# A change to a kernel

A Trainium2 kernel in raw Bass. Each change is traced through the code before it is run; then its result is given, and at the end why.

## The inputs

From the reference program:

~~~python
kernel_name = 'mk_seq_postln_d1_jaxref_r8_f10c4a'
~~~

The reference program's inputs, by name, type and shape:

~~~text
L0_attn_hidden_states: float32 [2, 512, 512]
L0_attn_Wq: float32 [512, 4096]
L0_attn_bq: float32 [4096]
L0_attn_Wk: float32 [512, 4096]
L0_attn_bk: float32 [4096]
L0_attn_Wv: float32 [512, 4096]
L0_attn_bv: float32 [4096]
L0_attn_Wo: float32 [4096, 512]
L0_attn_bo: float32 [512]
L0_attn_gq: float32 [4096]
L0_attn_gk: float32 [4096]
L0_ffn_gate_w: float32 [1376, 512]
L0_ffn_up_w: float32 [1376, 512]
L0_ffn_down_w: float32 [512, 1376]
L0_ffn_gate_a: float32 [16, 512]
L0_ffn_gate_b: float32 [1376, 16]
L0_ffn_up_a: float32 [16, 512]
L0_ffn_up_b: float32 [1376, 16]
L0_ffn_down_a: float32 [16, 1376]
L0_ffn_down_b: float32 [512, 16]
~~~

## The kernel

This version passes the check below. Parts that the changes do not touch are left out, as marked.

~~~python
import concourse.bass as bass
from concourse import mybir
from contextlib import ExitStack
F32 = mybir.dt.float32
F32R = mybir.dt.float32r
ALU = mybir.AluOpType
ACT = mybir.ActivationFunctionType
AX = mybir.AxisListType
P = 128
NB, S, D = 2, 512, 512
HEADS, DH = 32, 128
INNER = HEADS * DH
FF, RANK = 1376, 16
KC = D // P
TC = S // P
PAIRS = HEADS // 2
W2 = 2 * DH
RMS_EPS, LN_EPS = 1e-6, 1e-5
FLOAT_MIN = -3.4028234e38
GROUPS = FF // W2
REST = FF - GROUPS * W2
FC = GROUPS * 2 + 1
FIRST = ((0, 0), (1, 0), (0, 1), (1, 1))
LK = 80
def layer_kernel(nc, xT, x, wq, wk, wv, wo, bq, bk, bv, bo, gq, gk,
                 gate_w, up_w, down_w, lora_a, lora_b, x1_dram, out):
    ctx = ExitStack()
    with ctx:
        def sem(name):
            return ctx.enter_context(nc.semaphore(name))
        O_BANK = (4, 7)
        bank = [ctx.enter_context(nc.psum_tensor(f"bank{i}", [P, 512], F32)) for i in range(8)]
        def const(name, shape):
            return ctx.enter_context(nc.sbuf_tensor(name, shape, F32))
        ident = const("ident", [P, P])
        bq_c = const("bq_c", [P, HEADS])
        bk_c = const("bk_c", [P, HEADS])
        bv_c = const("bv_c", [P, HEADS])
# ... lines 39 to 44 stand in the diff
        row_max = const("row_max", [P, 8])
        neg_max = const("neg_max", [P, 8])
        carrier = const("carrier", [P, 8])
        row_sum = const("row_sum", [P, 8])
        inv_sum = const("inv_sum", [P, 8])
        ln_stats = const("ln_stats", [P, TC, 6])
        ln_mv = const("ln_mv", [P, TC, 2])
        ln_rstd = const("ln_rstd", [P, TC])
        with ExitStack() as region:
            def sa(name, shape, dt=F32):
                return region.enter_context(nc.sbuf_tensor(name, shape, dt))
# ... lines 56 to 58 left out
            slots = sa("slots", [P, 8, S])
# ... lines 60 to 71 left out
        with ExitStack() as region:
            def sf(name, shape, dt=F32):
                return region.enter_context(nc.sbuf_tensor(name, shape, dt))
            x1_rows = sf("x1_rows", [P, 4, D])
# ... lines 76 to 85 left out
            wd = sf("wd", [P, FC, D])
            wd_hi = sf("wd_hi", [P, 2, D], F32R)
            wd_lo = sf("wd_lo", [P, 2, D], F32R)
            hid_hi = sf("hid_hi", [P, FC, NB * S], F32R)
            hid_lo = sf("hid_lo", [P, FC, NB * S], F32R)
            act_f = sf("act_f", [P, 2, S])
        la_f = x1_rows[:, 0:3, :]
        def f(ap):
            return ap.bitcast(F32)
        const_in = sem("const_in")
# ... lines 96 to 101 stand in the diff
        xT_ready = sem("xT_ready")
        w_in = [sem(f"w_in{i}") for i in range(2)]
        w_hi_ready = [sem(f"w_hi_ready{i}") for i in range(2)]
# ... lines 105 to 110 left out
        rms_sum = sem("rms_sum")
        rms_step = sem("rms_step")
        rk_spread = sem("rk_spread")
        rk_ready = sem("rk_ready")
        qk_hi_ready = sem("qk_hi_ready")
        k_ready = sem("k_ready")
        q_ready = sem("q_ready")
# ... lines 118 to 124 stand in the diff
        pT_done = sem("pT_done")
        pT_hi_ready = sem("pT_hi_ready")
        pT_ready = sem("pT_ready")
# ... lines 128 to 131 left out
        v_ready = sem("v_ready")
# ... lines 133 to 135 left out
        res_in = sem("res_in")
        res_ready = sem("res_ready")
        merged = sem("merged")
# ... lines 139 to 145 stand in the diff
        x1_out = [sem(f"x1_out{i}") for i in range(NB)]
        la_in = sem("la_in")
        lora_zero = sem("lora_zero")
# ... lines 149 to 156 left out
        x1_in = [sem(f"x1_in{i}") for i in range(4)]
        x1T_done = sem("x1T_done")
        x1T_hi_ready = sem("x1T_hi_ready")
        x1T_ready = sem("x1T_ready")
        gate_done = sem("gate_done")
        up_done = sem("up_done")
        silu_done = sem("silu_done")
        h_done = sem("h_done")
# ... lines 165 to 171 stand in the diff
        USES = (2 * PAIRS + PAIRS // 2, PAIRS + PAIRS // 2)
        def use0(b, phase):
            return b * USES[0] + {"project": 0, "attend": PAIRS, "merge": 2 * PAIRS}[phase]
        def use1(b, phase):
            return b * USES[1] + {"project": 0, "merge": PAIRS}[phase]
        def free_wd(eng, n):
            if n % FC == FC - 1:
# ... lines 179 to 194 stand in the diff
        block = ctx.enter_context(nc.Block())
        @block.sync
        def _(sp):
# ... lines 198 to 201 left out
            def load_w(i, use, src):
                sp.wait_ge(w_ready[i], use)
                sp.dma_start(w_stage[i][:, :, :], src).then_inc(w_in[i], 16)
# ... lines 205 to 207 left out
            def load_wo(b, p):
                for i, use in ((0, use0(b, "merge") + p), (1, use1(b, "merge") + p)):
                    sp.wait_ge(w_ready[i], use)
# ... lines 211 to 221 left out
            def load_x1(n):
                sp.dma_start(x1_rows[:, n % 4, :], x1_v[:, n, :]).then_inc(x1_in[n % 4], 16)
# ... lines 224 to 228 left out
            for b in range(NB):
# ... lines 230 to 241 left out
                sp.dma_start(bo_rows[:, :], bo.partition_broadcast(P)).then_inc(res_in, 16)
                if b == NB - 1:
                    sp.wait_ge(lora_zero, 2)
                    for r in range(3):
                        sp.dma_start(la_f[32 * r:32 * r + RANK, :, :], lora_a).then_inc(la_in, 16)
                    load_gu(0, W2)
                    sp.wait_ge(la_ready, 2)
                    sp.wait_ge(x1_out[0], 16 * TC)
                    for n in range(TC):
                        load_x1(n)
                with sp.Fori(1, PAIRS // 2) as p:
                    load_wo(b, p)
# ... lines 254 to 263 stand in the diff
            with sp.Fori(2, GROUPS) as g:
                sp.wait_ge(gu_ready, 4 * g)
                load_gu(g, W2)
# ... lines 267 to 275 stand in the diff
            for i in range(4):
                sp.wait_ge(out_done[i], 32)
        @block.gpsimd
        def _(pool):
            pool.sem_inc(sq_added, 2)
# ... lines 281 to 286 stand in the diff
            for b in range(NB):
                h0 = HEADS * b
                pool.wait_ge(xT_ready, KC * (b + 1))
                pool.memset(slots[:, 4:6, :], 0.0).then_inc(acc_zero, 1)
# ... lines 291 to 293 left out
                with pool.Fori(0, PAIRS) as p:
                    for u in range(4):
# ... lines 296 to 299 left out
                        nc.gpsimd.tensor_tensor(acc, acc, slots[:, 6 + u % 2, :], ALU.add).then_inc(sq_added, 1)
                def k_low(h, hh):
                    pool.wait_ge(qk_hi_ready, 2 * h + 1)
                    nc.gpsimd.tensor_tensor(qk_lo[:, 1, :], ks[:, hh, :], f(qk_hi[:, 1, :]), ALU.subtract)\
                        .then_inc(k_ready, 1)
                def neg_maxima(h, e, c):
                    s = TC * e + c
                    pool.wait_ge(s_free, TC * h + c + 3)
# ... lines 308 to 314 stand in the diff
                with pool.Fori(0, PAIRS - 1) as p:
                    for e in range(2):
                        hh = 2 * p + e
                        for c in range(TC):
                            neg_maxima(h0 + hh + 1, 1 - e, c)
                            if e == 0 and c < 2:
                                pool.wait_ge(w_hi_ready[0], 2 * (use0(b, "attend") + p + 1) + c + 1)
# ... lines 322 to 345 left out
                for c in range(TC):
                    pool.wait_ge(ln_done, TC * b + c + 1)
                    pool.dma_start(x1_dram[(TC * b + c) * P:(TC * b + c + 1) * P, :], slots[:, c, :])\
                        .then_inc(x1_out[b], 16)
            def hid_low(n, par, j, b, rows):
                pool.wait_ge(h_hi_ready, n + 1)
                nc.gpsimd.tensor_tensor(hid_lo[0:rows, j, b * S:(b + 1) * S], act_f[0:rows, par, :],
                                        f(hid_hi[0:rows, j, b * S:(b + 1) * S]), ALU.subtract).then_inc(h_ready, 1)
            for n, (j, b) in enumerate(FIRST):
                hid_low(n, n % 2, j, b, P)
            with pool.Fori(1, GROUPS) as g:
                for jj in range(2):
                    for b in range(NB):
# ... lines 359 to 364 stand in the diff
            act.sem_inc(o_free, 2)
            def split_xT(b):
                act.wait_ge(x_in, 16 * (b + 1))
                for k in range(KC):
                    nc.scalar.activation(xT_hi[:, k, :], slots[:, 4 + k, :], ACT.Copy).then_inc(xT_hi_ready, 1)
# ... lines 370 to 376 stand in the diff
                for i in range(2):
                    nc.scalar.activation(gu_hi[jj][i][:, :, 0:w], gu_stage[i][:, :, jj * P:jj * P + w], ACT.Copy)\
# ... lines 379 to 381 left out
            for b in range(NB):
                h0 = HEADS * b
                act.wait_ge(xT_ready, KC * (b + 1))
                with act.Fori(0, PAIRS) as p:
                    for u in range(4):
                        unit = 4 * (b * PAIRS + p) + u
                        hh = 2 * p + u % 2
# ... lines 389 to 391 left out
                        nc.scalar.activation(slots[:, 6 + u % 2, :], src, ACT.Square,
                                             bias=(bq_c, bk_c)[u // 2][:, bass.ds(hh, 1)]).then_inc(squared, 1)
                        if u < 2:
                            nc.scalar.activation(qs[:, hh, :], src, ACT.Identity, bias=bqg[:, bass.ds(hh, 1)],
                                                 scale=gqk[:, bass.ds(hh, 1)]).then_inc(proj_free, 1)
# ... lines 397 to 401 left out
                def exps(h, e, c):
                    s = TC * e + c
                    act.wait_ge(max_ready, TC * h + c + 1)
                    nc.scalar.activation(slots[:, s, :], slots[:, s, :], ACT.Exp, bias=neg_max[:, s:s + 1],
                                         scale=rq[:, c:c + 1], accum_out=row_sum[:, s:s + 1]).then_inc(exp_done, 1)
                def pT_high(h, j):
                    act.wait_ge(pT_done, TC * h + j + 1)
                    act.wait_ge(pT_used, TC * h + j + 1)
                    nc.scalar.activation(pT_hi[:, j % 2, :], bank[2 + j % 2][:, :], ACT.Copy).then_inc(pT_hi_ready, 1)
                def v_high(pair, half):
                    act.wait_ge(v_done, 2 * pair + half + 1)
                    if half == 0:
                        act.wait_ge(pT_used, TC * 2 * pair + 2)
                    nc.scalar.activation(v_hi[:, 2 * half:2 * half + 2, :],
                                         bank[5 + half][:, :].rearrange("p (c n) -> p c n", c=2),
                                         ACT.Copy).then_inc(v_hi_ready, 1)
                def store_o(h, e, hh):
                    act.wait_ge(pT_used, TC * h + TC + 2)
                    nc.scalar.activation(qs[:, hh, :], bank[O_BANK[e]][:, :], ACT.Identity,
                                         bias=bv_c[:, bass.ds(hh, 1)]).then_inc(o_free, 1)
                act.wait_ge(proj_free, 4 * PAIRS * (b + 1) + 4)
                if b:
# ... lines 424 to 432 stand in the diff
                for c in range(TC - 1):
                    exps(h0, 0, c)
                act.wait_ge(s_done, TC * (h0 + 1))
                qk_high(1, 0)
                exps(h0, 0, TC - 1)
                qk_high(1, 1)
                v_high(PAIRS * b, 1)
                def head_step(hh, e, last):
                    h = h0 + hh
                    more = not (last and e)
                    pT_high(h, 0)
                    pT_high(h, 1)
                    if more:
                        exps(h + 1, 1 - e, 0)
                    pT_high(h, 2)
                    if more:
                        exps(h + 1, 1 - e, 1)
                    pT_high(h, 3)
                    if more:
                        exps(h + 1, 1 - e, 2)
                    if not last:
                        act.wait_ge(s_done, TC * (h + 2))
                        qk_high(hh + 2, 0)
                    if more:
                        exps(h + 1, 1 - e, 3)
                    if not last:
                        qk_high(hh + 2, 1)
                    store_o(h, e, hh)
# ... lines 461 to 467 left out
                def oT_high(hh):
                    for e in range(2):
                        act.wait_ge(oT_used, (HEADS - 1) * b + hh + e + 1)
                        nc.scalar.activation(qk_hi[:, e, :], qs[:, hh + e, :], ACT.Copy).then_inc(oT_hi_ready, 1)
                act.wait_ge(o_free, HEADS * (b + 1) + 2)
# ... lines 473 to 479 left out
                    for n in range(TC):
                        x1T_high(n)
# ... lines 482 to 489 stand in the diff
                nc.scalar.activation(act_f[0:rows, par, :], bank[4 + 2 * par][0:rows, :], ACT.Silu).then_inc(silu_done, 1)
                act.wait_ge(h_done, n + 3)
# ... lines 492 to 501 stand in the diff
            act.wait_ge(up_done, 4)
            gu_high(1, 1, P)
            with act.Fori(1, GROUPS - 1) as g:
                for jj in range(2):
                    for b in range(NB):
                        hidden(4 * g + 2 * jj + b, b, 2 * g + jj, b, P)
                    act.wait_ge(up_done, 4 * g + 2 * jj + 2)
# ... lines 509 to 516 left out
            def wd_high(b, j):
                rows = P if j < FC - 1 else REST
# ... lines 519 to 534 left out
        def _(dve):
# ... lines 536 to 552 left out
            def split_xT(b):
                for k in range(KC):
                    dve.wait_ge(xT_hi_ready, KC * b + k + 1)
                    nc.vector.tensor_tensor(xT_lo[:, k, :], slots[:, 4 + k, :], f(xT_hi[:, k, :]), ALU.subtract)\
                        .then_inc(xT_ready, 1)
            def split_lora(t, t_f, block_lo, w, count, done):
# ... lines 559 to 561 left out
                nc.vector.tensor_tensor(t[r, :, 0:w], t_f[r, :, 0:w], f(t[r, :, 0:w]), ALU.subtract).then_inc(done, 1)
            def x1T_low(n):
# ... lines 564 to 570 stand in the diff
                for i in range(2):
                    for half in range(2):
                        dve.wait_ge(fold_done, 6 * g + 2 * i + half + 1)
                        part = gu_stage[i][:, 2 * half:2 * half + 2, 0:w]
                        src = bank[first_bank + 2 * i + half][:, :].rearrange("p (k n) -> p k n", k=2)[:, :, 0:w]
                        nc.vector.tensor_tensor(part, src, part, ALU.add).then_inc(w_eff, 1)
            def fold_down(g, jj, rows):
                dve.wait_ge(fold_done, 6 * g + 5 + jj)
                part = wd[0:rows, bass.ds(2 * g + jj, 1), :].rearrange("p a n -> p (a n)")
                nc.vector.tensor_tensor(part, bank[jj][0:rows, :], part, ALU.add).then_inc(w_eff, 1)
            def gu_low(g, jj, w):
                for i in range(2):
                    dve.wait_ge(gu_hi_ready, 4 * g + 2 * jj + i + 1)
# ... lines 584 to 590 stand in the diff
                    else:
# ... lines 592 to 613 stand in the diff
            nc.vector.tensor_tensor(bqg[:, :], bq_c[:, :], gqk[:, :], ALU.mult).then_inc(bias_ready, 1)
            split_xT(0)
            for b in range(NB):
                h0 = HEADS * b
                if b:
                    dve.wait_ge(merged, TC * b)
# ... lines 620 to 623 left out
                with dve.Fori(1, PAIRS) as p:
                    for i in range(2):
                        dve.wait_ge(proj_done, 4 * (PAIRS * b + p) - 2 + 2 * i)
                        split_slab(i, (use0, use1)[i](b, "project") + p)
                dve.wait_ge(proj_done, 4 * PAIRS * (b + 1) - 2)
                split_slab(0, use0(b, "attend"))
                def q_low(h, hh):
                    dve.wait_ge(qk_hi_ready, 2 * h + 2)
# ... lines 632 to 643 stand in the diff
                                        ALU.mult).then_inc(rms_step, 1)
                nc.vector.tensor_scalar(neg_rq[:, :], rms[:, 0:TC], -(DH ** -0.5), None, ALU.mult)
                nc.vector.tensor_scalar(rq[:, :], rms[:, 0:TC], DH ** -0.5, None, ALU.mult).then_inc(rms_step, 1)
                def scale_scores(h, e, c):
# ... lines 648 to 650 left out
                    nc.vector.tensor_tensor_reduce(
                        out=slots[:, s, :], in0=bank[c % 2][:, :], in1=rk_rows[:, :], scale=1.0, scalar=FLOAT_MIN,
                        op0=ALU.mult, op1=ALU.max, accum_out=row_max[:, s:s + 1]).then_inc(s_free, 1)
                def normalise(h, e, half):
                    s = TC * e + 2 * half
                    dve.wait_ge(exp_done, TC * h + 2 * half + 2)
                    nc.vector.reciprocal(inv_sum[:, s:s + 2], row_sum[:, s:s + 2]).then_inc(inv_ready, 1)
                    dve.wait_ge(inv_ready, 2 * h + half + 1)
                    for c in range(2):
                        nc.vector.tensor_scalar(slots[:, s + c, :], slots[:, s + c, :], inv_sum[:, s + c:s + c + 1],
                                                None, ALU.mult).then_inc(p_ready, 1)
                def pT_low(h, j):
                    dve.wait_ge(pT_hi_ready, TC * h + j + 1)
                    nc.vector.tensor_tensor(pT_lo[:, j % 2, :], bank[2 + j % 2][:, :], f(pT_hi[:, j % 2, :]),
                                            ALU.subtract).then_inc(pT_ready, 1)
                def v_low(pair, half):
                    dve.wait_ge(v_hi_ready, 2 * pair + half + 1)
                    rows = slice(2 * half, 2 * half + 2)
                    nc.vector.tensor_tensor(v_lo[:, rows, :], bank[5 + half][:, :].rearrange("p (c n) -> p c n", c=2),
# ... lines 670 to 677 stand in the diff
                    scale_scores(h0, 0, c)
# ... lines 679 to 696 stand in the diff
                        w_high(0, 1)
                    pT_low(h, 2)
                    if more:
                        scale_scores(h + 1, 1 - e, 2)
                    pT_low(h, 3)
                    if more:
                        scale_scores(h + 1, 1 - e, 3)
                        normalise(h + 1, 1 - e, 0)
                        normalise(h + 1, 1 - e, 1)
# ... lines 706 to 717 stand in the diff
                    split_xT(1)
                else:
# ... lines 720 to 728 left out
                with dve.Fori(1, PAIRS // 2) as p:
                    for i in range(2):
                        dve.wait_ge(oT_used, (HEADS - 1) * b + 4 * p + 2 * i)
                        split_slab(i, (use0, use1)[i](b, "merge") + p)
            norm_rows(slots, TC, TC, 0, merged, res_ready)
            def hidden(n, par, rows):
                dve.wait_ge(silu_done, n + 1)
# ... lines 736 to 764 stand in the diff
                fold_down(g + 1, 0, P)
# ... lines 766 to 796 stand in the diff
            pe.sem_inc(oT_used, 2)
            def mm3(dst, a, b_, first, last):
                nc.tensor.matmul(dst, a[0], b_[0], start=first, stop=False)
# ... lines 800 to 809 stand in the diff
                for i in range(2):
                    for half in range(2):
                        for k in range(2):
                            kc = 2 * half + k
                            last = nc.tensor.matmul(
                                bank[first_bank + 2 * i + half][:, k * W2:k * W2 + w],
                                la[0:LK, i, kc * P:(kc + 1) * P], lb[0:LK, i, 0:w], start=True, stop=True)
                        last.then_inc(fold_done, 1)
            def fold_down(jj, rows):
                nc.tensor.matmul(bank[jj][0:rows, :], lb[0:LK, 2, jj * P:jj * P + rows], la[0:LK, 2, :],
                                 start=True, stop=True).then_inc(fold_done, 1)
            pe.wait_ge(xT_ready, KC)
            for b in range(NB):
                h0 = HEADS * b
# ... lines 824 to 827 left out
                with pe.Fori(0, PAIRS) as p:
                    for u in range(4):
# ... lines 830 to 834 left out
                        for k in range(KC):
                            cols = slice(e * DH, (e + 1) * DH)
                            last = mm3(bank[4 + u][:, :], (w_hi[i][:, k, cols], w_lo[i][:, k, cols]),
                                       (xT_hi[:, k, :], xT_lo[:, k, :]), k == 0, k == KC - 1)
                        last.then_inc(proj_done, 1)
                def values(half, c, use=None):
                    at = (2 * half + c) * P
# ... lines 842 to 849 left out
                    for k in range(KC):
                        last = nc.tensor.matmul(dst, xT_hi[:, k, at:at + P], w_lo[0][:, k, :], start=False,
# ... lines 852 to 861 left out
                def transpose_p(h, e, j):
# ... lines 863 to 865 left out
                    for c in range(TC):
                        last = nc.tensor.transpose(bank[2 + j % 2][:, c * P:(c + 1) * P],
# ... lines 868 to 876 left out
                def sum_squares(i):
                    for c in range(TC):
                        last = nc.tensor.matmul(bank[3][:, TC * i + c:TC * i + c + 1],
# ... lines 880 to 882 left out
                if b:
                    pe.wait_ge(ln_sum, TC)
# ... lines 885 to 887 left out
                values(0, 0, use0(b, "attend"))
                pe.wait_ge(sq_added, 4 * PAIRS * (b + 1) + 2)
# ... lines 890 to 896 stand in the diff
                values(1, 0)
                scores(h0, 2)
                scores(h0, 3)
# ... lines 900 to 902 left out
                def head_step(h, e, last, pair, first_v, second_v):
                    more = not (last and e)
                    def more_scores(c):
                        if more:
                            scores(h + 1, c)
                    transpose_p(h, e, 0)
                    transpose_p(h, e, 1)
# ... lines 910 to 924 stand in the diff
                    second_v()
                with pe.Fori(0, PAIRS - 1) as p:
                    for e in range(2):
                        pair = PAIRS * b + p
                        def first_v():
                            pe.wait_ge(v_ready, 2 * pair + e + 1)
# ... lines 931 to 934 left out
                def merge_head(hh, m, first, final):
                    i, e = m // 2, m % 2
                    pe.wait_ge(oT_ready, h0 + hh + 1)
                    rhs = [t[:, 2 * e:2 * e + 2, :].rearrange("p k n -> p (k n)") for t in (w_hi[i], w_lo[i])]
                    for c in range(TC):
                        last = mm3(bank[c][:, :], [t[:, e, c * P:(c + 1) * P] for t in (qk_hi, qk_lo)], rhs, first, final)
# ... lines 941 to 949 left out
                pe.wait_ge(s_free, TC * HEADS * (b + 1) + 2)
                pe.wait_ge(pT_ready, TC * HEADS * (b + 1) + 2)
                merge_four(0, True, False)
                if b == NB - 1:
                    pe.wait_ge(la_ready, 2)
                    pe.wait_ge(o_free, HEADS * NB + 2)
                    pe.wait_ge(v_ready, 2 * PAIRS * NB)
                    fold_gu(0, W2, 4)
                    for n in range(TC):
                        if n < 2:
                            pe.wait_ge(w_eff, n + 1)
                        else:
                            pe.wait_ge(x1T_ready, n - 1)
                        transpose_x1(n)
# ... lines 964 to 972 stand in the diff
                                   (gu_hi[jj][i][:, k, 0:rows], gu_lo[jj][i][:, k, 0:rows]),
                                   (x1T_hi[b][:, k, :], x1T_lo[b][:, k, :]), k == 0, k == KC - 1)
# ... lines 975 to 992 stand in the diff
            pe.wait_ge(w_eff, 8)
            fold_down(0, P)
            fold_down(1, P)
            def group(g, next_w, next_down):
                for b in range(NB):
# ... lines 998 to 1003 left out
                for jj, rows in enumerate(next_down):
                    fold_down(jj, rows)
            with pe.Fori(1, GROUPS - 1) as g:
                group(g, W2, (P, P))
            group(GROUPS - 1, REST, (REST,))
# ... lines 1009 to 1031 stand in the diff
    x = i["attn_hidden_states"].reshape(NB * S, D)
    def by_head(v):
        return v.reshape(HEADS, DH).T
# ... lines 1035 to 1056 left out
~~~

## The check

Each version is built for the chip and then run in the instruction-level simulator with its race detector on. The run must end, and the outputs must be finite and agree with the reference within bounds. A version can fail by a data race, a semaphore race, a deadlock, NaN or inf, wrong values, a read of memory that it has not written, or a refusal by the build. The simulator fills memory that was never written with NaN and refuses most reads of bytes that still belong to an earlier tile.

## Change 1, to the kernel above

~~~diff
--- before.py
+++ after.py
@@ -39,6 +39,7 @@
         gqk = const("gqk", [P, HEADS])
         gk_c = const("gk_c", [P, HEADS])
         bqg = const("bqg", [P, HEADS])
+        eps = const("eps", [P, 2])
         rms = const("rms", [P, 2 * TC])
         rq = const("rq", [P, TC])
         neg_rq = const("neg_rq", [P, TC])
@@ -96,6 +97,7 @@
         ident_zero = sem("ident_zero")
         ident_ready = sem("ident_ready")
         ones_ready = sem("ones_ready")
+        eps_ready = sem("eps_ready")
         bias_ready = sem("bias_ready")
         x_in = sem("x_in")
         xT_hi_ready = sem("xT_hi_ready")
@@ -118,7 +120,6 @@
         s_done = sem("s_done")
         s_free = sem("s_free")
         max_ready = sem("max_ready")
-        exp_table = sem("exp_table")
         exp_done = sem("exp_done")
         inv_ready = sem("inv_ready")
         p_ready = sem("p_ready")
@@ -139,7 +140,6 @@
         ln_sum = sem("ln_sum")
         ln_stat = sem("ln_stat")
         ln_mean = sem("ln_mean")
-        ln_var = sem("ln_var")
         ln_sqrt = sem("ln_sqrt")
         ln_inv = sem("ln_inv")
         ln_done = sem("ln_done")
@@ -165,7 +165,7 @@
         h_hi_ready = sem("h_hi_ready")
         h_ready = sem("h_ready")
         wd_hi_ready = sem("wd_hi_ready")
-        wd_ready = sem("wd_ready")
+        wd_ready = [sem(f"wd_ready{b}") for b in range(NB)]
         wd_used = sem("wd_used")
         down_done = sem("down_done")
         out_done = [sem(f"out_done{i}") for i in range(4)]
@@ -179,16 +179,26 @@
                 eng.wait_ge(down_done, TC * (n // FC + 1))
             else:
                 eng.wait_ge(wd_used, (FC - 1) * (n // FC) + n % FC + 1)
+        def ln_root(act, k0, c):
+            act.wait_ge(ln_mean, k0 + c + 1)
+            nc.scalar.activation(ln_rstd[:, c:c + 1], ln_mv[:, c, 1:2], ACT.Sqrt, bias=eps[:, 1:2]).then_inc(ln_sqrt, 1)
         def roots_out(act, b):
             for c in range(TC):
-                act.wait_ge(ln_var, TC * (NB + b) + c + 1)
-                nc.scalar.activation(ln_rstd[:, c:c + 1], ln_rstd[:, c:c + 1], ACT.Sqrt).then_inc(ln_sqrt, 1)
+                ln_root(act, TC * (NB + b), c)
                 if c:
                     store_out(act, b, c - 1)
             store_out(act, b, TC - 1)
         def store_out(act, b, c):
             act.wait_ge(ln_done, TC * (NB + b) + c + 1)
             act.dma_start(out[(TC * b + c) * P:(TC * b + c + 1) * P, :], x1_rows[:, c, :]).then_inc(out_done[c], 16)
+        def wd_low(eng, ops, b, j):
+            rows = P if j < FC - 1 else REST
+            n = FC * b + j
+            eng.wait_ge(wd_hi_ready, n + 1)
+            ops.tensor_tensor(wd_lo[0:rows, n % 2, :], wd[0:rows, j, :], f(wd_hi[0:rows, n % 2, :]),
+                              ALU.subtract).then_inc(wd_ready[b], 1)
+        def x1T_bank(n):
+            return 4 + n % 2 if n < TC else n - TC
         def flat(t, part):
             half = KC * W2 // 2
             return t[:, :, :].rearrange("p k n -> p (k n)")[:, part * half:(part + 1) * half]
@@ -254,10 +264,7 @@
             sp.wait_ge(gu_ready, 4)
             sp.wait_ge(lb_ready, 2)
             load_gu(1, W2)
-            sp.wait_ge(x1_out[1], 16 * TC)
-            sp.wait_ge(x1T_done, TC)
-            for n in range(TC, 2 * TC):
-                load_x1(n)
+            sp.wait_ge(merged, TC * NB)
             sp.dma_start(wd[:, 0:2 * GROUPS, :], down_w[0:GROUPS * W2, :].rearrange("(j p) n -> p j n", p=P))\
                 .then_inc(wd_in, 16)
             sp.dma_start(wd[0:REST, 2 * GROUPS, :], down_w[GROUPS * W2:FF, :]).then_inc(wd_in, 16)
@@ -267,9 +274,7 @@
             sp.wait_ge(gu_ready, 4 * GROUPS)
             sp.wait_ge(lb_ready, 2 * GROUPS)
             load_gu(GROUPS, REST)
-            sp.wait_ge(x1T_done, 2 * TC)
-            for n in range(TC):
-                load_x1(n)
+            sp.wait_ge(x1_out[1], 16 * TC)
             for n in range(TC, 2 * TC):
                 sp.wait_ge(out_done[n % 4], 16)
                 load_x1(n)
@@ -281,6 +286,8 @@
             pool.sem_inc(h_ready, 2)
             pool.memset(ident[:, :], 0.0).then_inc(ident_zero, 1)
             pool.memset(ones, 1.0).then_inc(ones_ready, 1)
+            pool.memset(eps[:, 0:1], RMS_EPS).then_inc(eps_ready, 1)
+            pool.memset(eps[:, 1:2], LN_EPS).then_inc(eps_ready, 1)
             pool.wait_ge(ident_zero, 1)
             pool.affine_select(out=ident[:, :], in_=ident[:, :], compare_op=ALU.not_equal, fill=1.0,
                                base=0, pattern=[[-1, P]], channel_multiplier=1).then_inc(ident_ready, 1)
@@ -308,7 +315,7 @@
                     nc.gpsimd.tensor_tensor(neg_max[:, s:s + 1], row_max[:, s:s + 1], neg_rq[:, c:c + 1],
                                             ALU.mult).then_inc(max_ready, 1)
                 k_low(h0, 0)
-                pool.wait_ge(rms_step, 5 * b + 5)
+                pool.wait_ge(rms_step, 4 * b + 4)
                 for c in range(TC):
                     neg_maxima(h0, 0, c)
                 k_low(h0 + 1, 1)
@@ -359,6 +366,8 @@
                         hid_low(4 * g + 2 * jj + b, b, 2 * g + jj, b, P)
             for b in range(NB):
                 hid_low(4 * GROUPS + b, b, 2 * GROUPS, b, REST)
+            for j in range(FC):
+                wd_low(pool, nc.gpsimd, 1, j)
         @block.scalar
         def _(act):
             act.sem_inc(proj_free, 4)
@@ -370,7 +379,7 @@
             def x1T_high(n):
                 act.wait_ge(x1T_done, n + 1)
                 nc.scalar.activation(x1T_hi[n // TC][:, :, (n % TC) * P:(n % TC + 1) * P],
-                                     bank[4 + n % 2][:, :].rearrange("p (k t) -> p k t", k=KC), ACT.Copy)\
+                                     bank[x1T_bank(n)][:, :].rearrange("p (k t) -> p k t", k=KC), ACT.Copy)\
                     .then_inc(x1T_hi_ready, 1)
             def gu_high(g, jj, w):
                 act.wait_ge(w_eff, 6 * g + 4)
@@ -424,9 +433,11 @@
                     act.wait_ge(merged, TC * b)
                 qk_high(0, 0)
                 qk_high(0, 1)
-                act.wait_ge(rms_step, 5 * b + 1)
-                nc.scalar.activation(rms[:, :], rms[:, :], ACT.Sqrt).then_inc(rms_step, 1)
-                nc.scalar.activation(carrier[:, 0:1], gk_c[:, 0:1], ACT.Exp).then_inc(exp_table, 1)
+                act.wait_ge(rms_sum, b + 1)
+                act.wait_ge(eps_ready, 2)
+                nc.scalar.activation(rms[:, :], bank[3][:, 0:2 * TC], ACT.Sqrt, bias=eps[:, 0:1], scale=1.0 / INNER)\
+                    .then_inc(rms_step, 1)
+                nc.scalar.activation(carrier[:, 0:1], gk_c[:, 0:1], ACT.Exp)
                 v_high(PAIRS * b, 0)
                 act.wait_ge(rk_spread, b + 1)
                 nc.scalar.activation(rk_rows[:, :], bank[2][:, :], ACT.Copy).then_inc(rk_ready, 1)
@@ -482,8 +493,7 @@
                 with act.Fori(2, PAIRS) as p:
                     oT_high(2 * p)
                 for c in range(TC):
-                    act.wait_ge(ln_var, TC * b + c + 1)
-                    nc.scalar.activation(ln_rstd[:, c:c + 1], ln_rstd[:, c:c + 1], ACT.Sqrt).then_inc(ln_sqrt, 1)
+                    ln_root(act, TC * b, c)
             def hidden(n, par, j, b, rows):
                 act.wait_ge(gate_done, n + 1)
                 act.wait_ge(h_ready, n + 1)
@@ -492,10 +502,11 @@
                 nc.scalar.activation(hid_hi[0:rows, j, b * S:(b + 1) * S], act_f[0:rows, par, :], ACT.Copy)\
                     .then_inc(h_hi_ready, 1)
             hidden(0, 0, *FIRST[0], P)
-            hidden(1, 1, *FIRST[1], P)
             for n in range(TC, 2 * TC):
                 x1T_high(n)
+            hidden(1, 1, *FIRST[1], P)
             hidden(2, 0, *FIRST[2], P)
+            act.wait_ge(x1_out[1], 16 * TC)
             act.wait_ge(up_done, 3)
             gu_high(1, 0, P)
             hidden(3, 1, *FIRST[3], P)
@@ -564,7 +575,7 @@
                 dve.wait_ge(x1T_hi_ready, n + 1)
                 at = slice((n % TC) * P, (n % TC + 1) * P)
                 nc.vector.tensor_tensor(x1T_lo[n // TC][:, :, at],
-                                        bank[4 + n % 2][:, :].rearrange("p (k t) -> p k t", k=KC),
+                                        bank[x1T_bank(n)][:, :].rearrange("p (k t) -> p k t", k=KC),
                                         f(x1T_hi[n // TC][:, :, at]), ALU.subtract).then_inc(x1T_ready, 1)
             def fold_gu(g, w, first_bank):
                 dve.wait_ge(gu_in, 80 * (g + 1))
@@ -584,7 +595,7 @@
                     nc.vector.tensor_tensor(gu_lo[jj][i][:, :, 0:w], gu_stage[i][:, :, jj * P:jj * P + w],
                                             f(gu_hi[jj][i][:, :, 0:w]), ALU.subtract).then_inc(gu_ready, 1)
             def norm_rows(rows, n0, k0, src_bank, product, residual, loads=None):
-                for c in range(TC):
+                def add(c):
                     dve.wait_ge(product, n0 + c + 1)
                     if residual is not None:
                         dve.wait_ge(residual, n0 + c + 1)
@@ -592,22 +603,27 @@
                         dve.wait_ge(x1_in[c], 16 * loads)
                     nc.vector.tensor_tensor(rows[:, c, :], bank[src_bank + c][:, :], rows[:, c, :], ALU.add)\
                         .then_inc(ln_sum, 1)
+                def invert(c):
+                    dve.wait_ge(ln_sqrt, k0 + c + 1)
+                    nc.vector.reciprocal(ln_rstd[:, c:c + 1], ln_rstd[:, c:c + 1]).then_inc(ln_inv, 1)
+                def apply(c):
+                    dve.wait_ge(ln_inv, k0 + c + 1)
+                    nc.vector.tensor_scalar(rows[:, c, :], rows[:, c, :], ln_mv[:, c, 0:1], ln_rstd[:, c:c + 1],
+                                            ALU.subtract, ALU.mult).then_inc(ln_done, 1)
+                add(0)
+                for c in range(TC):
+                    if c + 1 < TC:
+                        add(c + 1)
+                    if c:
+                        invert(c - 1)
                     dve.wait_ge(ln_sum, k0 + c + 1)
                     nc.vector.bn_stats(ln_stats[:, c, :], rows[:, c, :]).then_inc(ln_stat, 1)
+                    if c:
+                        apply(c - 1)
                     dve.wait_ge(ln_stat, k0 + c + 1)
                     nc.vector.bn_aggr(ln_mv[:, c, :], ln_stats[:, c, :]).then_inc(ln_mean, 1)
-                    dve.wait_ge(ln_mean, k0 + c + 1)
-                    nc.vector.tensor_scalar(ln_rstd[:, c:c + 1], ln_mv[:, c, 1:2], LN_EPS, None, ALU.add)\
-                        .then_inc(ln_var, 1)
-                    if c:
-                        norm_end(rows, k0, c - 1)
-                norm_end(rows, k0, TC - 1)
-            def norm_end(rows, k0, c):
-                dve.wait_ge(ln_sqrt, k0 + c + 1)
-                nc.vector.reciprocal(ln_rstd[:, c:c + 1], ln_rstd[:, c:c + 1]).then_inc(ln_inv, 1)
-                dve.wait_ge(ln_inv, k0 + c + 1)
-                nc.vector.tensor_scalar(rows[:, c, :], rows[:, c, :], ln_mv[:, c, 0:1], ln_rstd[:, c:c + 1],
-                                        ALU.subtract, ALU.mult).then_inc(ln_done, 1)
+                invert(TC - 1)
+                apply(TC - 1)
             dve.wait_ge(const_in, 80)
             nc.vector.tensor_tensor(gqk[:, :], gqk[:, :], gk_c[:, :], ALU.mult).then_inc(bias_ready, 1)
             dve.wait_ge(bias_ready, 1)
@@ -632,12 +648,9 @@
                     nc.vector.tensor_tensor(qk_lo[:, 0, :], qs[:, hh, :], f(qk_hi[:, 0, :]), ALU.subtract)\
                         .then_inc(q_ready, 1)
                 q_low(h0, 0)
-                dve.wait_ge(rms_sum, b + 1)
-                nc.vector.tensor_scalar(rms[:, :], bank[3][:, 0:2 * TC], 1.0 / INNER, RMS_EPS, ALU.mult, ALU.add)\
-                    .then_inc(rms_step, 1)
-                dve.wait_ge(rms_step, 5 * b + 2)
+                dve.wait_ge(rms_step, 4 * b + 1)
                 nc.vector.reciprocal(rms[:, :], rms[:, :]).then_inc(rms_step, 1)
-                dve.wait_ge(rms_step, 5 * b + 3)
+                dve.wait_ge(rms_step, 4 * b + 2)
                 nc.vector.tensor_tensor(slots[:, 5, :].rearrange("p (c t) -> p c t", c=TC),
                                         ident[:, :].rearrange("p (a t) -> p a t", a=1).broadcast_to([P, TC, P]),
                                         rms[:, TC:2 * TC].rearrange("p (c a) -> p c a", a=1).broadcast_to([P, TC, P]),
@@ -670,8 +683,6 @@
                                             f(v_hi[:, rows, :]), ALU.subtract).then_inc(v_ready, 1)
                 v_low(PAIRS * b, 0)
                 dve.wait_ge(rk_ready, b + 1)
-                if b == 0:
-                    dve.wait_ge(exp_table, 1)
                 if b:
                     dve.wait_ge(x1_out[0], 16 * TC)
                 for c in range(TC):
@@ -679,18 +690,17 @@
                 for half in range(2):
                     normalise(h0, 0, half)
                 q_low(h0 + 1, 1)
-                def head_step(h, hh, e, last, pair, use=None):
+                v_low(PAIRS * b, 1)
+                def head_step(h, hh, e, last, use=None, pair=None):
                     more = not (last and e)
                     pT_low(h, 0)
-                    if e == 0:
-                        v_low(pair, 1)
                     if more:
                         scale_scores(h + 1, 1 - e, 0)
-                    pT_low(h, 1)
                     if use is not None:
                         dve.wait_ge(w_in[0], 16 * (use + 1))
                         dve.wait_ge(v_done, 2 * pair + 2)
                         w_high(0, 0)
+                    pT_low(h, 1)
                     if more:
                         scale_scores(h + 1, 1 - e, 1)
                     if use is not None:
@@ -706,12 +716,13 @@
                     if not last:
                         q_low(h + 2, hh + 2)
                 with dve.Fori(0, PAIRS - 1) as p:
-                    head_step(h0 + 2 * p, 2 * p, 0, False, PAIRS * b + p, use0(b, "attend") + 1 + p)
-                    head_step(h0 + 2 * p + 1, 2 * p + 1, 1, False, PAIRS * b + p)
-                    v_low(PAIRS * b + p + 1, 0)
-                head_step(h0 + HEADS - 2, HEADS - 2, 0, True, PAIRS * (b + 1) - 1)
+                    head_step(h0 + 2 * p, 2 * p, 0, False, use0(b, "attend") + 1 + p, PAIRS * b + p)
+                    head_step(h0 + 2 * p + 1, 2 * p + 1, 1, False)
+                    for half in range(2):
+                        v_low(PAIRS * b + p + 1, half)
+                head_step(h0 + HEADS - 2, HEADS - 2, 0, True)
                 split_slab(0, use0(b, "merge"))
-                head_step(h0 + HEADS - 1, HEADS - 1, 1, True, PAIRS * (b + 1) - 1)
+                head_step(h0 + HEADS - 1, HEADS - 1, 1, True)
                 dve.wait_ge(pT_used, TC * HEADS * (b + 1) + 2)
                 split_slab(1, use1(b, "merge"))
                 if b == 0:
@@ -736,29 +747,30 @@
                 dve.wait_ge(up_done, n + 1)
                 nc.vector.tensor_tensor(act_f[0:rows, par, :], bank[5 + 2 * par][0:rows, :], act_f[0:rows, par, :],
                                         ALU.mult).then_inc(h_done, 1)
-            def prepare(g, w):
+            def split_lb(g, w):
                 dve.wait_ge(gu_in, 80 * (g + 1))
                 dve.wait_ge(fold_done, 6 * g)
                 split_lora(lb, lb_f, 1, w, 2 * g, lb_ready)
-                fold_gu(g, w, 0)
             hidden(0, 0, P)
-            hidden(1, 1, P)
             for n in range(TC, 2 * TC):
                 x1T_low(n)
-            hidden(2, 0, P)
+            hidden(1, 1, P)
+            split_lb(1, W2)
             dve.wait_ge(wd_in, 32)
             fold_down(0, 0, P)
             fold_down(0, 1, P)
-            prepare(1, W2)
+            hidden(2, 0, P)
+            fold_gu(1, W2, 0)
             gu_low(1, 0, P)
             hidden(3, 1, P)
             fold_down(1, 0, P)
             fold_down(1, 1, P)
             gu_low(1, 1, P)
             with dve.Fori(1, GROUPS - 1) as g:
-                for b in range(NB):
-                    hidden(4 * g + b, b, P)
-                prepare(g + 1, W2)
+                hidden(4 * g, 0, P)
+                split_lb(g + 1, W2)
+                hidden(4 * g + 1, 1, P)
+                fold_gu(g + 1, W2, 0)
                 gu_low(g + 1, 0, P)
                 for b in range(NB):
                     hidden(4 * g + 2 + b, b, P)
@@ -766,31 +778,22 @@
                 fold_down(g + 1, 1, P)
                 gu_low(g + 1, 1, P)
             g = GROUPS - 1
-            for b in range(NB):
-                hidden(4 * g + b, b, P)
-            prepare(GROUPS, REST)
+            hidden(4 * g, 0, P)
+            split_lb(GROUPS, REST)
+            hidden(4 * g + 1, 1, P)
+            fold_gu(GROUPS, REST, 0)
             gu_low(GROUPS, 0, REST)
             for b in range(NB):
                 hidden(4 * g + 2 + b, b, P)
             fold_down(GROUPS, 0, REST)
-            def wd_low(b, j):
-                rows = P if j < FC - 1 else REST
-                n = FC * b + j
-                dve.wait_ge(wd_hi_ready, n + 1)
-                nc.vector.tensor_tensor(wd_lo[0:rows, n % 2, :], wd[0:rows, j, :], f(wd_hi[0:rows, n % 2, :]),
-                                        ALU.subtract).then_inc(wd_ready, 1)
-            wd_low(0, 0)
-            wd_low(0, 1)
+            wd_low(dve, nc.vector, 0, 0)
+            wd_low(dve, nc.vector, 0, 1)
             for b in range(NB):
                 hidden(4 * GROUPS + b, b, REST)
             for j in range(2, FC):
-                wd_low(0, j)
-            for j in range(4):
-                wd_low(1, j)
-            norm_rows(x1_rows, 0, 2 * TC, 0, down_done, None, 3)
-            for j in range(4, FC):
-                wd_low(1, j)
-            norm_rows(x1_rows, TC, 3 * TC, 4, down_done, None, 4)
+                wd_low(dve, nc.vector, 0, j)
+            norm_rows(x1_rows, 0, 2 * TC, 0, down_done, None, 1)
+            norm_rows(x1_rows, TC, 3 * TC, 4, down_done, None, 2)
         @block.tensor
         def _(pe):
             pe.sem_inc(pT_used, 2)
@@ -800,10 +803,14 @@
                 nc.tensor.matmul(dst, a[0], b_[1], start=False, stop=False)
                 return nc.tensor.matmul(dst, a[1], b_[0], start=False, stop=last)
             def transpose_x1(n):
-                pe.wait_ge(x1_in[n % 4], 16 * (n // 4 + 1))
+                if n < TC:
+                    pe.wait_ge(x1_in[n], 16)
+                else:
+                    pe.wait_ge(ln_done, n + 1)
+                rows = (x1_rows if n < TC else slots)[:, n % TC, :]
                 for k in range(KC):
-                    last = nc.tensor.transpose(bank[4 + n % 2][:, k * P:(k + 1) * P],
-                                               x1_rows[:, n % 4, k * P:(k + 1) * P], ident[:, :])
+                    last = nc.tensor.transpose(bank[x1T_bank(n)][:, k * P:(k + 1) * P], rows[:, k * P:(k + 1) * P],
+                                               ident[:, :])
                 last.then_inc(x1T_done, 1)
             def fold_gu(g, w, first_bank):
                 pe.wait_ge(lb_ready, 2 * g + 2)
@@ -890,7 +897,7 @@
                 sum_squares(1).then_inc(rms_sum, 1)
                 values(0, 1)
                 scores(h0, 0)
-                pe.wait_ge(rms_step, 5 * b + 4)
+                pe.wait_ge(rms_step, 4 * b + 3)
                 nc.tensor.matmul(bank[2][:, :], ones, slots[:, 5, :], start=True, stop=True).then_inc(rk_spread, 1)
                 scores(h0, 1)
                 pe.wait_ge(proj_free, 4 * PAIRS * (b + 1) + 4)
@@ -910,15 +917,13 @@
                     more_scores(0)
                     more_scores(1)
                     if e == 0:
-                        pe.wait_ge(v_ready, 2 * pair + 1)
+                        pe.wait_ge(v_ready, 2 * pair + 2)
                     weighted(h, e, 0)
                     transpose_p(h, e, 2)
                     more_scores(2)
                     weighted(h, e, 1)
                     transpose_p(h, e, 3)
                     more_scores(3)
-                    if e == 0:
-                        pe.wait_ge(v_ready, 2 * pair + 2)
                     weighted(h, e, 2)
                     first_v()
                     weighted(h, e, 3)
@@ -964,9 +969,11 @@
                 with pe.Fori(1, PAIRS // 2 - 1) as p:
                     merge_four(p, False, False)
                 merge_four(PAIRS // 2 - 1, False, True)
-            def gate_up(n, par, j, jj, b, rows):
+            def gate_up(n, par, j, jj, b, rows, between=None):
                 pe.wait_ge(h_done, n + 1)
                 for i in range(2):
+                    if i and between:
+                        between()
                     pe.wait_ge(gu_ready, 2 * j + i + 1)
                     for k in range(KC):
                         last = mm3(bank[4 + 2 * par + i][0:rows, :],
@@ -975,18 +982,16 @@
                     last.then_inc((gate_done, up_done)[i], 1)
             pe.wait_ge(x1T_ready, TC)
             pe.wait_ge(w_eff, 4)
+            def second_x1T():
+                for n in range(TC, 2 * TC):
+                    transpose_x1(n)
             gate_up(0, 0, 0, 0, 0, P)
-            gate_up(1, 1, 1, 1, 0, P)
-            pe.wait_ge(h_done, 3)
-            for n in range(TC, 2 * TC):
-                if n >= TC + 2:
-                    pe.wait_ge(x1T_ready, n - 1)
-                transpose_x1(n)
+            gate_up(1, 1, 1, 1, 0, P, second_x1T)
+            for jj in range(2):
+                pe.wait_ge(x1T_ready, TC + jj + 1)
+                fold_down(jj, P)
             pe.wait_ge(x1T_ready, 2 * TC)
             gate_up(2, 0, 0, 0, 1, P)
-            pe.wait_ge(ln_sum, 2 * TC)
-            fold_down(0, P)
-            fold_down(1, P)
             pe.wait_ge(w_eff, 6)
             fold_gu(1, W2, 0)
             gate_up(3, 1, 1, 1, 1, P)
@@ -1009,23 +1014,32 @@
             for b in range(NB):
                 gate_up(4 * GROUPS + b, b, 2 * GROUPS, 0, b, REST)
             pe.wait_ge(w_eff, 6 * GROUPS + 5)
+            def down(b, j, c):
+                n = FC * b + j
+                rows = P if j < FC - 1 else REST
+                at = b * S + c * P
+                last = mm3(bank[4 * b + c][:, :], (hid_hi[0:rows, j, at:at + P], hid_lo[0:rows, j, at:at + P]),
+                           (wd_hi[0:rows, n % 2, :], wd_lo[0:rows, n % 2, :]), j == 0, j == FC - 1)
+                if j == FC - 1:
+                    last.then_inc(down_done, 1)
+                return last
+            def down_ready(b, j):
+                pe.wait_ge(wd_ready[b], j + 1)
+                pe.wait_ge(h_ready, (4 * GROUPS + b if j == FC - 1 else 4 * (FC // 2) - 1 if j > 1 else 3) + 3)
             for b in range(NB):
                 if b:
                     pe.wait_ge(h_done, 4 * GROUPS + NB + 2)
-                for j in range(FC):
-                    n = FC * b + j
-                    rows = P if j < FC - 1 else REST
-                    pe.wait_ge(wd_ready, n + 1)
-                    pe.wait_ge(h_ready, (4 * GROUPS + b if j == FC - 1 else 4 * (FC // 2) - 1 if j > 1 else 3) + 3)
+                for j in range(FC - 2 if b else FC):
+                    down_ready(b, j)
                     for c in range(TC):
-                        at = b * S + c * P
-                        last = mm3(bank[4 * b + c][:, :],
-                                   (hid_hi[0:rows, j, at:at + P], hid_lo[0:rows, j, at:at + P]),
-                                   (wd_hi[0:rows, n % 2, :], wd_lo[0:rows, n % 2, :]), j == 0, j == FC - 1)
-                        if j == FC - 1:
-                            last.then_inc(down_done, 1)
+                        last = down(b, j, c)
                     if j < FC - 1:
                         last.then_inc(wd_used, 1)
+            down_ready(1, FC - 2)
+            down_ready(1, FC - 1)
+            for c in range(TC):
+                down(1, FC - 2, c)
+                down(1, FC - 1, c)
 def arranged(inputs):
     import numpy as np
     i = {k.replace("L0_", ""): np.asarray(v) for k, v in inputs.items()}
~~~

### Trace

1. Hunks in order.
- `eps [P, 2]` and `eps_ready` are added; `exp_table` and `ln_var` go; `wd_ready` becomes two semaphores.
- Helpers: `ln_root` (Sqrt of `ln_mv` with an `eps` bias into `ln_rstd`), a shared `wd_low`, and `x1T_bank` (4 + n % 2, then banks 0..3).
- SP: `wd` now loads after `merged` 8; batch 1 rows load once, late; batch 0 rows are not reloaded.
- Pool: two memsets, the `rms_step` stride becomes 4, and `wd_low` for batch 1 is added.
- ACT: Sqrt straight from `bank[3]`, `ln_root`, `hidden(1)` after the second `x1T_high` calls, and an `x1_out[1]` wait.
- DVE: pipelined `norm_rows`, both `v_low` halves together, `w_high(0, 0)` earlier, `split_lb` apart from `fold_gu`, and `wd_low` for batch 0 only.
- PE: batch 1 transposes read `slots`; `v_ready` is waited once; `second_x1T` and the early `fold_down` calls are added; the last two `down` chunks are interleaved.

2. Is `eps` written before each read? Pool writes both columns with two increments. ACT waits `eps_ready` 2 before its first Sqrt in b = 0, and every `ln_root` comes later on that queue. The bias is a per-partition [P, 1] operand, a form the Trainium skill's ScalarE page gives, and that engine may read PSUM.

3. `rms_step` now counts Sqrt 1, reciprocal 2, the `slots[:, 5]` product 3, and `rq` 4. The waits are DVE 4b+1 and 4b+2, PE 4b+3, Pool 4b+4. For b = 1 they are 5, 6, 7, 8, all attainable. Could PE overwrite `bank[3]` under ACT's read? Its next use follows `pe.wait_ge(rms_step, 4 * b + 3)`, which implies the Sqrt ended. Old `rms` readers are ordered through Pool's `rms_step` wait, `max_ready` and ACT's `exps`.

4. Removing `exp_table` removes only a wait around a write to `carrier`; DVE still waits `rk_ready` b+1, which ACT's Copy into `rk_rows`, issued after that write, increments.

5. `norm_rows` by hand, k0 = 4: add(0), add(1), stats(0) at `ln_sum` 5, aggr(0) gives `ln_mean` 5. ACT's `ln_root` takes 5 and gives `ln_sqrt` 5. Trip c = 1: add(2), invert(0) at `ln_sqrt` 5, stats(1), apply(0) at `ln_inv` 5, aggr(1). Trip c = 3 has no add, inverts row 2, then invert(3) and apply(3) end it. There is no cycle, since aggr(c) precedes invert(c).

6. Could ACT overwrite `ln_rstd` under an earlier apply? Before the second norm, DVE itself waits `x1_out[0]`, which follows every `ln_done`. Before the third, the slot transposes wait `ln_done` and DVE later needs `x1T_ready`. Before the fourth, row c needs `x1_in` 32, hence `out_done`, hence `ln_done`. Each link is a semaphore. `ln_mv` is rewritten only after `ln_sqrt`.

7. The `v_low` move. In the prologue ACT runs `v_high(PAIRS * b, 1)` after `qk_high(1, 1)`; DVE does `q_low(h0 + 1, 1)` and then `v_low(…, 1)`. The loop's end takes halves 0 and 1 of pair p+1, so `v_ready` reaches 2·pair+2 before e = 0 of the next pair asks for it. The writes to `v_hi` follow `pT_used` ≥ 8·pair + 2, so the old pair's `weighted` calls are over; `v_low` inherits that through `v_hi_ready`. For the last pair both halves are done after loop trip 14. ACT lines 461–467 and PE lines 931–934 are left out; the printed ACT `head_step` holds no `v_high`, so nothing printed makes a cycle. `w_high(0, 0)` keeps its waits on `w_in` and `v_done`.

8. Batch 1 transposes: for n = 4, PE waits `ln_done` 5, reads `slots[:, 0]`, and writes bank 0. Row 0's add had read bank 0 before its apply. For n = 7, row 3 and bank 3 wait on 8. They sit between the gate and up halves of `gate_up(1)`, which uses banks 6 and 7. ACT runs `hidden(0)`, `x1T_high(4..7)`, `hidden(1)`; DVE matches, so the up half is not awaited too soon.

9. `fold_down(jj)` rewrites bank jj after `x1T_ready` 5 + jj. `x1T_low` waits for `x1T_high`, so both readers are finished. Then `x1T_ready` 8 frees banks 2 and 3, and `w_eff` 6 frees 0 and 1 before `fold_gu(1)`. DVE's `split_lb(1)` waits `fold_done` 6 = 4 + 2, already issued by PE; PE later needs `lb_ready` 4 from it. ACT's `gu_high(1, 0)` needs `w_eff` 10 = 6 + 4, produced before DVE's `hidden(3)`. In a middle trip g = 2, `split_lb(3)` needs `fold_done` 18, and group 2 is entered after the folds that complete 18.

10. Memory overlay. The second region reuses the first's bytes. Does the earlier `wd` load strike live `slots`? SP waits `merged` 8, which finishes the matmuls, but `norm_rows` still works on `slots`, and Pool's DMA and PE still read it. The offsets depend on lines 56–58 and 76–85, left out. ACT's `x1_out[1]` wait before `hidden(3)` protects the later chunks of `hid_hi` and, through `h_hi_ready`, those of `hid_lo`; that would suit `slots` lying under them. No printed line puts `wd`, or `hid_hi[:, 0, S:]` written by `hidden(2)`, on `slots`. This stays open and cannot be called a fault.

11. `x1_rows`: batch 0 rows stay after their transposes; the norm waits `x1_in` 16 and adds in place. Batch 1 loads wait `x1_out[1]` 64 and `out_done` 16; the norm waits 32. The DRAM rows are complete, and the final `out_done` is 32.

12. `wd_low` on Pool: inputs and output are in SBUF, legal for that engine. n = 11 writes `wd_lo` half 1, last used by n = 9. `wd_hi_ready` 12 comes from ACT's `wd_high`, whose body is left out; `free_wd` gives the wait `wd_used` 10, PE having consumed n = 9. For n = 21 the need is n = 19, `wd_used` 19 = 10 + 9, and PE's shortened loop makes exactly nine. The unincremented n = 20 and 21 have no later user. Batch 1 counts `wd_ready[1]` up to 11, and the interleaved chunks wait 10 and 11. Banks 4..7 each get start at j = 0 and stop at j = 10, then one `down_done`.

13. Weighing: counts, banks and orders close everywhere printed. The riskiest new access is PE's read of `slots` for batch 1 beside the early `wd` load; the read itself is closed by `pe.wait_ge(ln_done, n + 1)`, while the overlay rests on hidden offsets and would show as a data race. The forecast is a pass, with that reserve.

Verdict before the run: it passes the check (chance of passing: 73 in 100).

### Result

The version passed the check.

## Why change 1 passed

A near version failed with a semaphore race:

~~~text
SemaphoreRace: Pool (I-743) increments semaphore 179:wd_ready from 11 to 12 and is not ordered after PE (I-4928)'s wait for it >= 11, which can be met by DVE (I-2825) (incremented it to 11) and also by this update: on hardware the wait may pass after either.
~~~

From that version to this one:

~~~diff
--- before.py
+++ after.py
@@ -166,5 +166,5 @@
         h_ready = sem("h_ready")
         wd_hi_ready = sem("wd_hi_ready")
-        wd_ready = sem("wd_ready")
+        wd_ready = [sem(f"wd_ready{b}") for b in range(NB)]
         wd_used = sem("wd_used")
         down_done = sem("down_done")
@@ -197,5 +197,5 @@
             eng.wait_ge(wd_hi_ready, n + 1)
             ops.tensor_tensor(wd_lo[0:rows, n % 2, :], wd[0:rows, j, :], f(wd_hi[0:rows, n % 2, :]),
-                              ALU.subtract).then_inc(wd_ready, 1)
+                              ALU.subtract).then_inc(wd_ready[b], 1)
         def x1T_bank(n):
             return 4 + n % 2 if n < TC else n - TC
@@ -1025,5 +1025,5 @@
                 return last
             def down_ready(b, j):
-                pe.wait_ge(wd_ready, FC * b + j + 1)
+                pe.wait_ge(wd_ready[b], j + 1)
                 pe.wait_ge(h_ready, (4 * GROUPS + b if j == FC - 1 else 4 * (FC // 2) - 1 if j > 1 else 3) + 3)
             for b in range(NB):
~~~

The easiest place to break is the down projection, where DVE runs `wd_low` for batch 0 and Pool for batch 1. The line that keeps it right is `.then_inc(wd_ready[b], 1)` with `pe.wait_ge(wd_ready[b], j + 1)`: each semaphore has one incrementing engine, so a count names one in-order stream of chunks.

With FC = 11, the near version kept one `wd_ready` and waited `FC * b + j + 1`. For b = 0, j = 10 PE waits for 11, meant to be DVE's eleventh increment. Pool's first batch 1 chunk is n = 11. Its way to start is `wd_hi_ready` 12, and the ring reuse it inherits, as far as printed, asks `wd_used` 10, which PE gives after j = 9. That precedes PE's wait for 11 and needs only DVE's tenth increment, so nothing orders Pool's increment after that wait or after DVE's eleventh increment. The message names exactly this: Pool takes `wd_ready` from 11 to 12, unordered after PE's wait for 11, which DVE's increment or Pool's can meet. Were Pool ahead of DVE's last chunk, PE could read `wd_lo` for n = 10 early (not run). The rule comes from the message: a wait must not be one that one engine's increment or, in its place, an unordered increment of another engine can meet.

Two other new handovers rest on `pe.wait_ge(ln_done, n + 1)` for `slots` and on `x1T_ready` for banks 0 to 3 after the transposes.

On a chip. No chip run of this version is shown, and a pass in the simulator leaves that open.

The trace in hindsight. The forecast was right. Step 12 decided it, with separate counts for `wd_ready[1]`, but it never asked what a count shared by DVE and Pool would allow, so the real risk was closed by counting only.

Step 6 is false in "DVE later needs x1T_ready": DVE increments `x1T_ready`; its `x1T_low` waits `x1T_hi_ready` n + 1, and ACT, which writes `ln_rstd`, waits `x1T_done` n + 1. The order holds through these.

Step 10 rested on left-out offsets of the second region, step 7 on left-out ACT and PE lines, step 12 on the body of `wd_high`. The pass settles the step 10 overlay doubt and the step 7 cycle doubt for the checker.

To carry over. When a change moves part of a producer loop to a second engine, check whether both engines increment one semaphore and whether the second's increment is ordered, for every wait meant for the first, after that wait or after the increments it counts; if not, give each its own semaphore.
